# A change to a kernel

A Trainium2 kernel in raw Bass. Each change is traced through the code before it is run; then its result is given, and at the end why.

## The inputs

From the reference program:

~~~python
kernel_name = 'mk_vit_tower_cls_d2_tok_img4096_r4_eeacc0'
~~~

The reference program's inputs, by name, type and shape:

~~~text
x: float32 [32, 128, 64, 2]
cls_tok: float32 [1, 1, 1024]
L0_tok_log_dt: float32 [128, 2]
L0_tok_Lambda: float32 [64, 2]
L0_attn_Wqk_w: float32 [256, 1024]
L0_attn_Wqk_b: float32 [256]
L0_attn_Wv_w: float32 [128, 1024]
L0_attn_Wv_b: float32 [128]
L0_attn_Wo_w: float32 [1024, 128]
L0_attn_Wo_b: float32 [1024]
L0_ffn_W_org: float32 [1024, 1024]
L0_ffn_lora_down: float32 [8, 1024, 64]
L0_ffn_lora_up: float32 [8, 64, 1024]
L0_ffn_lora_keys: float32 [8, 128]
L0_ffn_Wq: float32 [128, 1024]
L1_attn_eta: float32 [1]
L1_ffn_gamma: float32 [1024]
L1_ffn_beta: float32 [1024]
L1_ffn_w1: float32 [1024, 1024]
L1_ffn_b1: float32 [1024]
L1_ffn_w3: float32 [1024, 1024]
L1_ffn_b3: float32 [1024]
~~~

## The kernel

This version passes the check below. Parts that the changes do not touch are left out, as marked.

~~~python
from contextlib import ExitStack
import math
import concourse.bass as bass
from concourse import mybir
F32 = mybir.dt.float32
BF16 = mybir.dt.bfloat16
I32 = mybir.dt.int32
F16 = mybir.dt.float16
ALU = mybir.AluOpType
ACT = mybir.ActivationFunctionType
X = mybir.AxisListType.X
P = 128
B, T, N, D = 32, 128, 64, 1024
KT = D // P
HEADS, HD = 8, 16
KEYS = T + 1
EXPERTS, RANK = 8, 64
RT = EXPERTS * RANK // P
LN_EPS = 1e-5
MAGIC = 12582912.0
QMAX = 127.0
CHUNKS, WIDTH = 4, 256
GROUP = 8
# ... lines 24 to 26 left out
X_SCALE, W_TOP, U_SCALE = 256.0, 32000.0, 2.0 ** -10
# ... lines 28 to 36 left out
        if name not in self.found:
            self.found[name] = self.nc.alloc_semaphore(f"{self.phase}_{name}")
        return self.found[name]
def after(eng, sem, count):
    if not isinstance(count, int) or count > 0:
        eng.wait_ge(sem, count)
def capped(count):
# ... lines 44 to 62 stand in the diff
        def sb(name, shape, dt=F32):
            return ctx.enter_context(nc.sbuf_tensor(name, shape, dt))
        def ps(name, shape):
            return ctx.enter_context(nc.psum_tensor(name, shape, F32))
        W = sb("tok_w", [P, T, B])
        Wswap = sb("tok_wswap", [P, T, B])
        A1 = sb("tok_a1", [P, T, CHUNKS])
# ... lines 70 to 74 left out
        with ExitStack() as sub:
            def tmp(name, shape, dt=F32):
                return sub.enter_context(nc.sbuf_tensor(name, shape, dt))
# ... lines 78 to 91 left out
            pt = [sub.enter_context(nc.psum_tensor(f"tok_pt{i}", [P, 4, T], F32)) for i in range(2)]
            sub_s = Sems(nc, sub, "toks")
            with nc.Block() as block:
# ... lines 95 to 115 left out
                def _(pe):
                    pe.wait_ge(sub_s["ident"], 2)
                    pe.wait_ge(sub_s["xn"], 64)
                    for j in range(16):
# ... lines 120 to 123 left out
                        src = (xn if j < 8 else xs)
# ... lines 125 to 153 left out
                    def go(ins):
                        count[0] += 1
                        ins.then_inc(sub_s["dve"], 1)
                        dve.wait_ge(sub_s["dve"], count[0])
# ... lines 158 to 246 left out
        stage = [sb(f"tok_st{i}", [P, GROUP, WIDTH]) for i in range(2)]
# ... lines 248 to 294 left out
                def exps(i, turn, odd):
                    act.wait_ge(s["arg"], i + 1)
                    act.activation(arg[odd][:], arg[odd][:], ACT.Exp).then_inc(s["exp"], 1)
# ... lines 298 to 317 left out
                def store(i, turn, odd):
                    sp.wait_ge(s["staged"], i + 1)
                    for a in range(CHUNKS):
                        sp.dma_start(x0_dram[:, bass.ds(i * GROUP, GROUP), a * WIDTH:(a + 1) * WIDTH],
                                     stage[odd][a * B:(a + 1) * B]).then_inc(s[f"stored{odd}"], 16)
# ... lines 323 to 325 left out
def transpose_tile(pe, out, src, ident, rows=P):
    for kt in range(KT):
        last = pe.transpose(out[:, kt, :rows], src[:, kt * P:(kt + 1) * P], ident[:rows, :rows])
    return last
def norm_stats(dve, s, tag, done, src, st, mv, ve, tick):
    rows = src.shape[0]
    dve.bn_stats(st[:rows, 0, :], src[:, 0:D // 2])
    dve.bn_stats(st[:rows, 1, :], src[:, D // 2:D]).then_inc(s[tag + "_bn"], 1)
    dve.wait_ge(s[tag + "_bn"], done + 1)
    finish_stats(dve, s, tag, done, st, mv, ve, tick, rows)
def finish_stats(dve, s, tag, done, st, mv, ve, tick, rows=P):
# ... lines 337 to 339 left out
    dve.tensor_scalar(ve[:rows, :], mv[:rows, 1:2], LN_EPS, None, ALU.add).then_inc(s[tag + "_ve"], 1)
class Chain:
    def __init__(self, eng, sem):
        self.eng, self.sem, self.count = eng, sem, 0
# ... lines 344 to 347 left out
def weight_phase(nc, w, ident, dram):
    with ExitStack() as ctx:
        s = Sems(nc, ctx, "wt")
        def sb(name, shape, dt=F32):
            return ctx.enter_context(nc.sbuf_tensor(name, shape, dt))
        flat = [sb(f"wt_flat{i}", [P, D]) for i in range(5)]
        small = sb("wt_keys", [EXPERTS, P])
# ... lines 355 to 357 left out
        sc = {m: sb(f"wt_sc{m}", [P, 1]) for m in ("w1", "w3")}
# ... lines 359 to 365 left out
        tiles = [(dram["wqk"].rearrange("(h c) d -> h c d", c=2)[:, 0, :], w["wq"]),
                 (dram["wqk"].rearrange("(h c) d -> h c d", c=2)[:, 1, :], w["wk"]),
                 (dram["wv"], w["wv"]), (dram["wrouter"], w["wrouter"]),
                 (dram["wo"].rearrange("(t p) h -> p t h", p=P), w["wo"])]
        with nc.Block() as block:
            @block.sync
            def _(sp):
                def load(i, turn, odd):
                    after(sp, s["org_t"], i - 1)
                    after(sp, s["w3_q"], i - 1)
                    rows = bass.ds(i * P, P)
                    for m in ("org", "w1", "w3"):
                        sp.dma_start(raw[m, odd][:], dram[m][rows, :]).then_inc(s[f"raw{odd}"], 16)
# ... lines 379 to 476 left out
def attend_phase(nc, w, ident, carried, dram):
    with ExitStack() as ctx:
        def sb(name, shape, dt=F32):
            return ctx.enter_context(nc.sbuf_tensor("at_" + name, shape, dt))
        def ps(name, shape):
            return ctx.enter_context(nc.psum_tensor("at_" + name, shape, F32))
        SC = HD ** 0.5 * HEADS ** 0.5
        bo = sb("bo", [P, D])
        bv = sb("bv", [P, HEADS, HD])
        bqk = sb("bqk", [P, 2])
        mask = sb("mask", [P, HEADS])
        mhalf = sb("mhalf", [P, 1])
        qc = sb("qc", [P, 1])
        kc = sb("kc", [P, 1])
        vc = sb("vc", [P, HEADS, HD + 1])
        qcbd = sb("qcbd", [P, HEADS])
        kcbd = sb("kcbd", [P, HEADS])
        vall = sb("vall", [P, B, HD + 1, HEADS])
        sct = sb("sct", [P, B, HEADS])
        mean = sb("mean", [P, KT, B])
        st, mv, tick = sb("st", [P, 2, 6]), sb("mv", [P, 2]), sb("tick", [P, 1])
        ve, rstd = sb("ve", [P, 1]), sb("rstd", [P, 1])
        st1, mv1 = sb("st1", [P, 2, 6]), sb("mv1", [P, 2])
        ve1, rstd1 = sb("ve1", [P, 1]), sb("rstd1", [P, 1])
        ones = sb("ones", [P, 1])
# ... lines 502 to 511 stand in the diff
        qkv = ps("qkv", [P, 4, P])
        scores = ps("scores", [P, HEADS, P])
        small = ps("small", [P, 512])
        y = ps("y", [P, D])
# ... lines 516 to 521 stand in the diff
                    sp.dma_start(clsb[:], dram["cls"].rearrange("a b d -> (a b d)").partition_broadcast(P)).then_inc(s["cls"], 16)
                    sp.dma_start(bqk[:], dram["bqk"].rearrange("(h c) -> h c", c=2)).then_inc(s["in"], 16)
# ... lines 524 to 529 stand in the diff
                    pool.memset(mask[:], 1.0).then_inc(s["mask"], 1)
                    pool.wait_ge(s["mask"], 2)
                    pool.affine_select(out=mask[:], in_=mask[:], compare_op=ALU.is_ge, fill=0.0, base=0,
                                       pattern=[[-HD, HEADS]], channel_multiplier=1).then_inc(s["mask"], 1)
                    pool.wait_ge(s["mask"], 3)
                    pool.affine_select(out=mask[:], in_=mask[:], compare_op=ALU.is_ge, fill=0.0, base=HD - 1,
                                       pattern=[[HD, HEADS]], channel_multiplier=-1).then_inc(s["mask"], 1)
                    pool.wait_ge(s["ln_ve"], 1)
                    pool.tensor_tensor(rstd[:], ve[:], mhalf[:], ALU.pow).then_inc(s["rstd"], 1)
                @block.vector
                def _(dve):
# ... lines 541 to 550 left out
                    dve.tensor_scalar(xl[:], clsb[:], mv[:, 0:1], rstd[:], ALU.subtract, ALU.mult).then_inc(s["xl"], 1)
# ... lines 552 to 564 left out
                    dve.wait_ge(s["in"], 48)
                    dve.wait_ge(s["mask"], 4)
                    dve.wait_ge(s["ones"], 1)
                    dve.tensor_scalar(qc[:], qkv[:, 0, 0:1], bqk[:, 0:1], None, ALU.add)
                    dve.tensor_scalar(kc[:], qkv[:, 1, 0:1], bqk[:, 1:2], None, ALU.add)
                    dve.tensor_tensor(vc[:, :, 0:HD], qkv[:, 2, :].rearrange("p (h e) -> p h e", h=HEADS), bv[:],
                                      ALU.add).then_inc(s["c"], 1)
# ... lines 572 to 577 stand in the diff
                    pe.transpose(small[0:1, 0:P], wtop[:], ident[:]).then_inc(s["wrow"], 1)
                    pe.wait_ge(s["xl"], 1)
                    transpose_tile(pe, big, xl, ident).then_inc(s["t"], 1)
                    pe.wait_ge(s["wvec"], 1)
                    pe.matmul(small[:, 256:258], ones_row[:], wvec[:], start=True, stop=True).then_inc(s["wspread"], 1)
                    pe.wait_ge(s["xT"], 1)
                    for j, (name, swap) in enumerate((("wq", False), ("wk", False), ("wv", True))):
# ... lines 585 to 589 left out
                def _(act):
                    act.wait_ge(s["t"], 1)
                    act.activation(xT[:], big[:], ACT.Copy).then_inc(s["xT"], 1)
                    act.wait_ge(s["wscale"], 1)
                    act.activation(wpair[:, 0], w["wqkv"][:], ACT.Copy, scale=wscale[:, 0:1]).then_inc(s["whi"], 1)
        with ExitStack() as sub:
# ... lines 596 to 769 stand in the diff
                        dve.tensor_tensor(o2[:], small[:, 0:HEADS * (HD + 1)].rearrange("p (h e) -> p h e", h=HEADS),
                                          o1[:], ALU.add).then_inc(s["o2"], 1)
                        dve.wait_ge(s["o2"], b + 1)
                        dve.reciprocal(rs[:], o2[:, :, HD]).then_inc(s["rs"], 1)
# ... lines 774 to 832 stand in the diff
            s = Sems(nc, sub, "am")
            HB = T // HEADS
            z = sb2("z", [P, 2, KEYS])
            zs, zr = sb2("zs", [P, 2]), sb2("zr", [P, 2])
            ztop = sb2("ztop", [P, 2])
            ztmp = sb2("ztmp", [P, 2, KEYS])
            pc = sb2("pc", [P, 2, P])
# ... lines 840 to 847 left out
            x1c, t32 = (w["head"][:B, i, :] for i in range(2))
            xlc = sb2("xlc", [B, D])
            xlcT = sb2("xlcT", [P, KT, B])
            meanT = sb2("meanT", [P, KT, B])
            qr = sb2("qr", [P, B])
            sel = sb2("sel", [EXPERTS, RT, P])
# ... lines 854 to 860 stand in the diff
            top1, rtop = sb2("top1", [1, 3]), sb2("rtop", [1, 3])
            vec = sb2("vec", [1, 4])
            both, gdi, onesr = sb2("both", [1, 2]), sb2("gdi", [1, 1]), sb2("onesr", [1, P])
            with nc.Block() as block:
                @block.gpsimd
                def _(pool):
# ... lines 867 to 874 left out
                        pool.tensor_tensor(rstd[:B], ve[:B], mhalf[:B], ALU.pow).then_inc(s["rstd"], 1)
# ... lines 876 to 885 left out
                def _(pe):
# ... lines 887 to 910 left out
                    for half in range(2):
                        cols = slice(half * 512, half * 512 + 512)
# ... lines 913 to 926 left out
                    def base(half):
                        cols = slice(half * 512, half * 512 + 512)
# ... lines 929 to 946 left out
                    for half in range(2):
                        cols = slice(half * 512, half * 512 + 512)
# ... lines 949 to 961 left out
                @block.scalar
                def _(act):
                    act.wait_ge(s["zc"], 1)
                    for t in range(2):
                        last = act.activation(z[:, t, :], ztmp[:, t, :], ACT.Exp, accum_out=zs[:, t:t + 1])
                    last.then_inc(s["ze"], 1)
# ... lines 968 to 974 stand in the diff
                @block.vector
                def _(dve):
                    go = Chain(dve, s["dve"])
                    def largest(n):
                        first, end = FFN_PARTS[n]
                        dve.tensor_reduce(top[:, n:n + 1], w["raw"][:, first:end, :].rearrange("p s d -> p (s d)"),
# ... lines 981 to 999 left out
                    dve.tensor_copy(pcc[:].rearrange("p t r -> p (t r)"), y[0:1, 0:2 * P]).then_inc(s["pc"], 1)
# ... lines 1001 to 1035 left out
                    dve.tensor_copy(tick[:], ones[:]).then_inc(s["top"], 1)
# ... lines 1037 to 1062 left out
                    dve.tensor_copy(carried["scale"][:], scores[:, 4, 0:4])
def split_phase(nc, w, ident, carried, xc_dram):
    with ExitStack() as ctx:
        s = Sems(nc, ctx, "sp")
        def sb(name, shape, dt=F32):
            return ctx.enter_context(nc.sbuf_tensor("sp_" + name, shape, dt))
        scale = carried["scale"]
# ... lines 1070 to 1097 left out
def last_phase(nc, w, ident, carried, dram):
    with ExitStack() as ctx:
        def sb(name, shape, dt=F32):
            return ctx.enter_context(nc.sbuf_tensor("tw_" + name, shape, dt))
        def ps(name, shape, dt=F32):
            return ctx.enter_context(nc.psum_tensor("tw_" + name, shape, dt))
        rows = {n: sb("row_" + n, [P, D]) for n in ("gamma", "beta", "b1", "b3")}
        eta = sb("eta", [P, 1])
        mhalf = sb("mhalf", [P, 1])
        x1 = [sb(f"x1_{i}", [P, D]) for i in range(2)]
# ... lines 1108 to 1111 left out
        xT = [w["spare"][:, 0, :].bitcast(F16).rearrange("p (s k) -> p s k", k=P), sb("xT", [P, 2 * KT, P], F16)[:]]
# ... lines 1113 to 1118 left out
        qT, q2T = sb("qT", [P, KT, P], BF16), sb("q2T", [P, KT, P], BF16)
        st, mv, tick = sb("st", [P, 2, 6]), sb("mv", [P, 2]), sb("tick", [P, 1])
        st3, mv3 = sb("st3", [P, 2, 6]), sb("mv3", [P, 2])
        (ve, rstd, rp1, nbm, v3, s3, am, sx, inv, am2, sx2, inv2, low, rsum, rinv, es, gc) = (
            sb(n, [P, 1]) for n in ("ve", "rstd", "rp1", "nbm", "v3", "s3", "am", "sx", "inv", "am2", "sx2",
                                    "inv2", "low", "rsum", "rinv", "es", "gc"))
# ... lines 1125 to 1131 left out
        sums, pcc = sb("sums", [1, B]), sb("pcc", [1, B])
# ... lines 1133 to 1139 left out
        pt, turns = gram[:, 0:P], ubank[:].rearrange("p a b -> p (a b)")
# ... lines 1141 to 1168 left out
                    def load(b, turn, odd):
                        after(sp, s["x2_1"], b - 1)
                        sp.dma_start(x1[odd][:], dram["x1"][b]).then_inc(s[f"x1_{odd}"], 16)
# ... lines 1172 to 1192 left out
                    def store(b, turn, odd):
                        sp.wait_ge(s["o"], b + 1)
                        sp.dma_start(dram["out"][b, 1:, :] if isinstance(b, int) else
                                     dram["out"][bass.ds(b, 1), 1:, :].rearrange("a t d -> (a t) d"),
                                     ob[:]).then_inc(s["stored"], 16)
# ... lines 1198 to 1214 left out
                        def stage(b, turn, odd):
                            after(pe, s[f"x2_{half}"], b)
                            cols = slice(half * 512, half * 512 + 512)
                            for kt in range(first, end):
                                hi, lo = (w["pair"][:, kt, k, cols] for k in range(2))
                                pe.matmul(y[:, cols], xT[odd][:, kt, :], hi, start=(kt == 0), stop=False)
                                pe.matmul(y[:, cols], xT[odd][:, kt, :], lo, start=False, stop=False)
                                pe.matmul(y[:, cols], xT[odd][:, KT + kt, :], hi, start=False, stop=False)
# ... lines 1223 to 1242 left out
                    def turn_p(b, turn, odd):
                        pe.wait_ge(s["prob"], b + 1)
                        pe.wait_ge(s["pc3"], b + 1)
                        pe.wait_ge(s["um"], capped(b + 2))
                        pe.transpose(pt, prob[:, 0:P], ident[:]).then_inc(s["pt"], 1)
                        pe.transpose(turns[0:3, 0:P], pc3[:], ident[:])
                        pe.transpose(turns[0:1, P:2 * P], gc[:], ident[:]).then_inc(s["rowt"], 1)
# ... lines 1250 to 1297 left out
                    def high(b, turn, odd):
                        act.wait_ge(s["xm"], b + 1)
                        after(act, s["readt"], b)
                        after(act, s["xmT"], 16 * b)
                        act.activation(xmh, xm[:], ACT.Copy).then_inc(s["xmh"], 1)
# ... lines 1303 to 1310 left out
                    def exps(b, turn, odd):
                        act.activation(warm[:, 1:2], warm[:, 2:3], ACT.Exp)
                        act.wait_ge(s["low"], b + 1)
                        after(act, s["es"], b)
                        act.activation(prob[:], gram[:, 0:KEYS], ACT.Exp, bias=low[:], scale=-X_SCALE ** -2,
                                       accum_out=rsum[:])\
                           .then_inc(s["prob"], 1)
# ... lines 1318 to 1321 left out
                    def p_out(b, turn, odd):
                        act.wait_ge(s["pt"], b + 1)
                        act.activation(pTh[:], pt, ACT.Copy, scale=P_SCALE).then_inc(s["pTh"], 1)
# ... lines 1325 to 1345 left out
                        pool.tensor_tensor(rstd[:], ve[:], mhalf[:], ALU.pow).then_inc(s["rstd"], 1)
# ... lines 1347 to 1453 left out
                            dve.scalar_tensor_tensor(x2[:, cols], y[:, cols], carried["scale"][:, 3:4], x1[odd][:, cols],
                                                     ALU.mult, ALU.add).then_inc(s[f"x2_{half}"], 1)
# ... lines 1456 to 1556 left out
def tower_program(nc, x, cls_tok, log_dt, lam, wqk, bqk, wv, bv, wo, bo, worg, down, up, keys, wq, eta,
# ... lines 1558 to 1562 left out
    with ExitStack() as ctx:
        def sb(name, shape, dt=F32):
            return ctx.enter_context(nc.sbuf_tensor(name, shape, dt))
        ident = sb("ident", [P, P])
# ... lines 1567 to 1611 left out
~~~

## The check

Each version is built for the chip and then run in the instruction-level simulator with its race detector on. The run must end, and the outputs must be finite and agree with the reference within bounds. A version can fail by a data race, a semaphore race, a deadlock, NaN or inf, wrong values, a read of memory that it has not written, or a refusal by the build. The simulator fills memory that was never written with NaN and refuses most reads of bytes that still belong to an earlier tile. The race detector takes semaphore waits and drains, with what follows from them, as order. Queue order serves between TensorE's matmuls and transposes, except in the row-tile case below; on another engine it does not order a compute instruction's write after an earlier compute instruction's read, whatever the distance. It also counts as data races, when nothing orders them, two engines on one PSUM bank and 32-partition quadrant, reads included; two matmuls from different row tiles of one tiling mode into one bank and quadrant; and two Pool instructions in which different Q7 cores both read or both write the same 16 partitions, the cores being counted from each operand's start partition. A wait on an engine's compute instruction covers its earlier compute instructions. Most reads of SBUF or PSUM bytes last written under another tensor's name are refused, padding included.

## Change 1, to the kernel above

~~~diff
--- before.py
+++ after.py
@@ -44,19 +44,19 @@
     return min(count, B) if isinstance(count, int) else count
 def spread(ap, axis, shape):
     return ap.unsqueeze(axis).to_broadcast(shape)
-def pipeline(eng, stages, head, tail, total=B):
+def pipeline(eng, stages, head, tail, total=B, unroll=2):
     offsets = [offset for _, offset in stages]
-    def step(turn, odd, static):
+    def step(turn, k, static):
         for stage, offset in stages:
-            if not static or 0 <= 2 * turn + odd + offset < total:
-                stage(2 * turn + odd + offset, turn + (odd + offset) // 2, (odd + offset) % 2)
+            if not static or 0 <= unroll * turn + k + offset < total:
+                stage(unroll * turn + k + offset, turn + (k + offset) // unroll, (k + offset) % unroll)
     for i in range(-max(offsets), head):
-        step(i // 2, i % 2, True)
-    with eng.Fori(head // 2, tail // 2) as turn:
-        step(turn, 0, False)
-        step(turn, 1, False)
+        step(i // unroll, i % unroll, True)
+    with eng.Fori(head // unroll, tail // unroll) as turn:
+        for k in range(unroll):
+            step(turn, k, False)
     for i in range(tail, total - min(offsets)):
-        step(i // 2, i % 2, True)
+        step(i // unroll, i % unroll, True)
 def token_phase(nc, x, log_dt, lam_in, x0_dram, ident):
     with ExitStack() as ctx:
         s = Sems(nc, ctx, "tok")
@@ -502,10 +502,11 @@
         xl = sb("xl", [P, D])
         xT = sb("xT", [P, KT, P])
         pair16 = xT[:].rearrange("p a b -> p (a b)").bitcast(F16).rearrange("p (k a b) -> p k a b", k=2, a=KT)
-        xTh, xTl = pair16[:, 0], pair16[:, 1]
+        eo, kus, kb = sb("eo", [P, 2]), sb("kus", [P, 2]), sb("kb", [P, 2])
+        bo3, ones3 = sb("bo3", [3, D], BF16), sb("ones3", [3, P], BF16)
         wpair = sb("wpair", [P, 2, 3, KT, P], F16)
         unscale = sb("unscale", [P, 1])
-        mone, nb1 = sb("mone", [P, 1]), sb("nb1", [P, 1])
+        mone = sb("mone", [P, 1])
         wtop, wm, wvec = sb("wtop", [P, 1]), sb("wm", [1, 1]), sb("wvec", [1, 2])
         ones_row, wscale = sb("ones_row", [1, P]), sb("wscale", [P, 2])
         big = ps("big", [P, KT, P])
@@ -516,6 +517,8 @@
         with ExitStack() as sub:
             s = Sems(nc, sub, "ac")
             clsb = sub.enter_context(nc.sbuf_tensor("at_clsb", [P, D], F32))
+            piece = sub.enter_context(nc.sbuf_tensor("at_piece", [1, 3, D], BF16))
+            rest = sub.enter_context(nc.sbuf_tensor("at_rest", [1, D], F32))
             with nc.Block() as block:
                 @block.sync
                 def _(sp):
@@ -524,6 +527,10 @@
                     sp.dma_start(bv[:].rearrange("p h e -> p (h e)"), dram["bv"].partition_broadcast(P)).then_inc(s["in"], 16)
                     sp.dma_start(bo[:], dram["bo"].partition_broadcast(P)).then_inc(s["in"], 16)
                     sp.wait_ge(s["in"], 48)
+                    sp.wait_ge(s["pieces"], 1)
+                    for k in range(3):
+                        sp.dma_start(bo3[k:k + 1, :], piece[:, k, :]).then_inc(s["bo3"], 16)
+                    sp.wait_ge(s["bo3"], 48)
                 @block.gpsimd
                 def _(pool):
                     pool.memset(mhalf[:], -0.5).then_inc(s["mask"], 1)
@@ -572,6 +579,15 @@
                     dve.wait_ge(s["c"], 1)
                     dve.tensor_scalar(qcbd[:], mask[:], qc[:], None, ALU.mult)
                     dve.tensor_scalar(kcbd[:], mask[:], kc[:], None, ALU.mult)
+                    dve.memset(ones3[:], 1.0)
+                    go(dve.tensor_reduce(eo[:], mask[:].rearrange("p (a b) -> p b a", b=2), X, ALU.add))
+                    dve.tensor_scalar(kus[:], eo[:], unscale[:], None, ALU.mult)
+                    dve.tensor_scalar(kb[:], eo[:], bqk[:, 1:2], None, ALU.mult)
+                    go(dve.tensor_copy(piece[:, 0, :], bo[0:1, :]))
+                    go(dve.tensor_tensor(rest[:], bo[0:1, :], piece[:, 0, :], ALU.subtract))
+                    go(dve.tensor_copy(piece[:, 1, :], rest[:]))
+                    go(dve.tensor_tensor(rest[:], rest[:], piece[:, 1, :], ALU.subtract))
+                    dve.tensor_copy(piece[:, 2, :], rest[:]).then_inc(s["pieces"], 1)
                 @block.tensor
                 def _(pe):
                     pe.wait_ge(s["wtop"], 1)
@@ -596,174 +612,209 @@
             def sb2(name, shape, dt=F32):
                 return sub.enter_context(nc.sbuf_tensor("at_" + name, shape, dt))
             s = Sems(nc, sub, "at")
-            x0, xb = ([w["down"][:, 4 * n + 2 * i:4 * n + 2 * i + 2, :].rearrange("p a b -> p (a b)") for i in range(2)]
-                      for n in range(2))
+            RING = 4
+            x0 = [w["down"][:, 2 * k:2 * k + 2, :].rearrange("p a b -> p (a b)") for k in range(RING)]
             x1 = [w["up"][:, i, :] for i in range(2)]
             xl1 = w["up"][:, 2, :]
-            kbd = w["up"][:, 3, :].rearrange("p (h k) -> p h k", h=HEADS)
+            xp = w["up"][:, 3, :].bitcast(F16)
+            xh, xlow = xp[:, 0:D], xp[:, D:2 * D]
+            xTh, xTl = pair16[:, 0], pair16[:, 1]
             p = [sb2(f"p_{i}", [P, HEADS, KEYS]) for i in range(2)]
-            qT, kT = sb2("qT", [P, P]), sb2("kT", [P, P])
-            top, top2 = sb2("top", [P, HEADS]), sb2("top2", [P, HEADS])
+            qT = sb2("qT", [P, P])
+            kEO = sb2("kEO", [P, 2, P])
+            top, top2, ntop = sb2("top", [P, HEADS]), sb2("top2", [P, HEADS]), sb2("ntop", [P, HEADS])
             pT = sb2("pT", [P, HEADS, P])
             o1, o2 = sb2("o1", [P, HEADS, HD + 1]), sb2("o2", [P, HEADS, HD + 1])
             rs, rstd8 = sb2("rs", [P, HEADS]), sb2("rstd8", [P, 1])
             rstd18 = sb2("rstd18", [P, 1])
             xl1h, xl1l = ([w["head"][:, i, :].bitcast(F16)[:, k * D:(k + 1) * D] for i in range(2)] for k in range(2))
             ones16 = sb2("ones16", [P, 1], F16)
-            nb0, xscale = sb2("nb0", [P, 1]), sb2("xscale", [P, 1])
+            nb0, nb1 = sb2("nb0", [P, 1]), sb2("nb1", [P, 1])
             ao, aoT = sb2("ao", [P, P]), sb2("aoT", [P, P])
+            def stats(dve, tag, done, src, st, mv, ve):
+                dve.bn_stats(st[:, 0, :], src[:, 0:D // 2])
+                dve.bn_stats(st[:, 1, :], src[:, D // 2:D]).then_inc(s[tag + "_bn"], 1)
+                dve.wait_ge(s[tag + "_bn"], done + 1)
+                dve.memset(tick[:], 0.0)
+                dve.bn_aggr(mv[:], st[:]).then_inc(s[tag + "_mv"], 1)
+                dve.wait_ge(s[tag + "_mv"], done + 1)
+                dve.tensor_scalar(ve[:], mv[:, 1:2], LN_EPS, X_SCALE ** -2, ALU.add, ALU.mult).then_inc(s[tag + "_ve"], 1)
             with nc.Block() as block:
                 @block.sync
                 def _(sp):
-                    def load(b, turn, odd):
-                        after(sp, s["xl"], b - 1)
-                        after(sp, s["xb"], b - 1)
-                        sp.dma_start(x0[odd][:], dram["x0"][b]).then_inc(s[f"x0_{odd}"], 16)
-                    def store(b, turn, odd):
+                    def load(b, turn, k):
+                        after(sp, s["x1"], b - 3)
+                        sp.dma_start(x0[k][:], dram["x0"][b]).then_inc(s[f"x0_{k}"], 16)
+                    def turn_h(b, turn, k):
+                        sp.wait_ge(s["ones16"], 1)
+                        sp.wait_ge(s["xh"], b + 1)
+                        after(sp, s["qkv"], b)
+                        sp.dma_start_transpose(xTh, xh).then_inc(s["xTh"], 16)
+                    def turn_l(b, turn, k):
+                        sp.wait_ge(s["ones16"], 1)
+                        sp.wait_ge(s["xlow"], b + 1)
+                        sp.dma_start_transpose(xTl, xlow).then_inc(s["xTl"], 16)
+                    def store(b, turn, k):
                         sp.wait_ge(s["x1"], b + 1)
-                        sp.dma_start(dram["x1"][b], x1[odd][:]).then_inc(s[f"stored{odd}"], 16)
-                    def store_pair(b, turn, odd):
+                        sp.dma_start(dram["x1"][b], x1[k % 2][:]).then_inc(s[f"stored{k % 2}"], 16)
+                    def store_pair(b, turn, k):
                         sp.wait_ge(s["xl1l"], b + 1)
-                        sp.dma_start(dram["xp"][b], w["head"][:, odd, :].bitcast(F16)).then_inc(s[f"paired{odd}"], 16)
-                    pipeline(sp, [(load, 2), (store_pair, -3), (store, -2)], 6, 28)
+                        sp.dma_start(dram["xp"][b], w["head"][:, k % 2, :].bitcast(F16)).then_inc(s[f"paired{k % 2}"], 16)
+                    pipeline(sp, [(store, -2), (load, 2), (turn_h, 1), (turn_l, 1), (store_pair, -2)], 8, 28, unroll=RING)
                     for odd in range(2):
                         sp.wait_ge(s[f"stored{odd}"], 16 * (B // 2))
                         sp.wait_ge(s[f"paired{odd}"], 16 * (B // 2))
                 @block.tensor
                 def _(pe):
-                    def turn_x(b, turn, odd):
-                        pe.wait_ge(s["xl"], b + 1)
-                        after(pe, s["pT"], b - 1)
-                        transpose_tile(pe, big, xl, ident).then_inc(s["t"], 1)
-                    def values(b, turn, odd):
+                    def project(b, turn, k):
+                        pe.wait_ge(s["xTh"], 16 * (b + 1))
+                        pe.wait_ge(s["xTl"], 16 * (b + 1))
+                        after(pe, s["kv"], b)
+                        after(pe, s["mean"], b - 3)
+                        for j, swap in enumerate((False, False, True)):
+                            for kt in range(KT):
+                                wh, wl = wpair[:, 0, j, kt, :], wpair[:, 1, j, kt, :]
+                                xhi, xlo = xTh[:, kt, :], xTl[:, kt, :]
+                                products = ((xhi, wh), (xhi, wl), (xlo, wh)) if swap else ((wh, xhi), (wh, xlo), (wl, xhi))
+                                for n, (l, r) in enumerate(products):
+                                    last = pe.matmul(qkv[:, j, :], l, r, start=(kt == 0 and n == 0),
+                                                     stop=(kt == KT - 1 and n == 2))
+                        last.then_inc(s["qkv"], 1)
+                    def turn_p(b, turn, k):
+                        pe.wait_ge(s["p"], b + 1)
+                        after(pe, s["pT"], b)
+                        for h in range(HEADS):
+                            last = pe.transpose(big[:, h, :], p[k % 2][:, h, 0:P], ident[:])
+                        last.then_inc(s["pt"], 1)
+                    def score(b, turn, k):
+                        pe.wait_ge(s["kv"], b + 1)
+                        after(pe, s["p"], b)
+                        for part in range(2):
+                            for parity in range(2):
+                                for g in (part, part + 2):
+                                    rows = slice(32 * g, 32 * g + 32)
+                                    last = pe.matmul(scores[:, 2 * g + parity, :], qT[rows, :], kEO[rows, parity, :],
+                                                     start=True, stop=True)
+                            if part == 0:
+                                pe.matmul(small[:, 256:256 + HEADS], qT[:], kcbd[:], start=True, stop=True)
+                            else:
+                                last.then_inc(s["s"], 1)
+                                for parity in range(2):
+                                    last = pe.matmul(small[:, 264:264 + HEADS], kEO[:, parity, :], qcbd[:], start=(parity == 0),
+                                                     stop=(parity == 1))
+                                last.then_inc(s["sc"], 1)
+                    def values(b, turn, k):
                         pe.wait_ge(s["pT"], b + 1)
                         for h in range(HEADS):
                             last = pe.matmul(small[:, h * (HD + 1):(h + 1) * (HD + 1)], pT[:, h, :],
                                              vall[:, bass.ds(b, 1), :, h].rearrange("p a e -> p (a e)"),
                                              start=True, stop=True)
                         last.then_inc(s["pv"], 1)
-                    def project(b, turn, odd):
-                        pe.wait_ge(s["xT"], b + 1)
-                        after(pe, s["kv"], b)
-                        after(pe, s["mean"], b - 3)
-                        for j, swap in enumerate((False, False, True)):
-                            for kt in range(KT):
-                                wh, wl = wpair[:, 0, j, kt, :], wpair[:, 1, j, kt, :]
-                                xh, xlow = xTh[:, kt, :], xTl[:, kt, :]
-                                products = ((xh, wh), (xh, wl), (xlow, wh)) if swap else ((wh, xh), (wh, xlow), (wl, xh))
-                                for n, (l, r) in enumerate(products):
-                                    last = pe.matmul(qkv[:, j, :], l, r, start=(kt == 0 and n == 0),
-                                                     stop=(kt == KT - 1 and n == 2))
-                        last.then_inc(s["qkv"], 1)
-                    def turn_o(b, turn, odd):
-                        pe.wait_ge(s["ao"], b + 1)
-                        after(pe, s["mean"], b - 2)
-                        pe.transpose(qkv[:, 3, :], ao[:], ident[:]).then_inc(s["aot"], 1)
-                    def mean_x(b, turn, odd):
+                    def mean_x(b, turn, k):
                         pe.wait_ge(s["xl1l"], b + 1)
-                        after(pe, s["mean"], b)
-                        pe.wait_ge(s["aoT"], capped(b + 3))
+                        pe.wait_ge(s["kv"], capped(b + 4))
                         for kt in range(KT):
                             cols = slice(kt * P, (kt + 1) * P)
-                            pe.matmul(qkv[:, 3, kt:kt + 1], xl1h[odd][:, cols], ones16[:], start=True, stop=False)
-                            last = pe.matmul(qkv[:, 3, kt:kt + 1], xl1l[odd][:, cols], ones16[:], start=False, stop=True)
+                            pe.matmul(qkv[:, 3, kt:kt + 1], xl1h[k % 2][:, cols], ones16[:], start=True, stop=False)
+                            last = pe.matmul(qkv[:, 3, kt:kt + 1], xl1l[k % 2][:, cols], ones16[:], start=False, stop=True)
                         last.then_inc(s["meant"], 1)
-                    def score(b, turn, odd):
-                        after(pe, s["sm1"], b)
-                        for half in range(2):
-                            pe.wait_ge(s[f"kbd{half}"], b + 1)
-                            heads = slice(half * 4, half * 4 + 4)
-                            pe.matmul(scores[:, heads, :], qT[:], kbd[:, heads, :], start=True, stop=True)\
-                              .then_inc(s[f"s{half}"], 1)
-                        after(pe, s["o2"], b)
-                        pe.matmul(small[:, 256:256 + HEADS], qT[:], kcbd[:], start=True, stop=True)
-                        last = pe.matmul(small[:, 264:264 + HEADS], kT[:], qcbd[:], start=True, stop=True)
-                        last.then_inc(s["sc"], 1)
-                    def out_project(b, turn, odd):
+                    def turn_o(b, turn, k):
+                        pe.wait_ge(s["ao"], b + 1)
+                        after(pe, s["x1"], b)
+                        pe.transpose(y[:, 0:P], ao[:], ident[:]).then_inc(s["aot"], 1)
+                    def out_project(b, turn, k):
                         pe.wait_ge(s["aoT"], b + 1)
-                        after(pe, s["x1"], b)
                         for half in range(2):
                             cols = slice(half * 512, half * 512 + 512)
-                            last = pe.matmul(y[:, cols], aoT[:], w["wo"][:, cols], start=True, stop=True)
+                            pe.matmul(y[:, cols], aoT[:], w["wo"][:, cols], start=True, stop=False)
+                            last = pe.matmul(y[:, cols], ones3[:], bo3[:, cols], start=False, stop=True)
                         last.then_inc(s["y"], 1)
-                    def turn_p(b, turn, odd):
-                        pe.wait_ge(s["xT"], capped(b + 2))
-                        for h in range(HEADS):
-                            if h % 4 == 0:
-                                pe.wait_ge(s[f"p{h // 4}"], b + 1)
-                            last = pe.transpose(big[:, h, :], p[odd][:, h, 0:P], ident[:])
-                        last.then_inc(s["pt"], 1)
                     pe.wait_ge(s["ones16"], 1)
-                    pipeline(pe, [(project, 0), (values, -1), (score, 0), (turn_o, -1), (turn_x, 1), (mean_x, -3),
-                                  (out_project, -1), (turn_p, 0)], 6, 28)
+                    pipeline(pe, [(project, 0), (turn_p, -1), (score, 0), (values, -1), (mean_x, -3), (turn_o, -1),
+                                  (out_project, -1)], 8, 28, unroll=RING)
                 @block.scalar
                 def _(act):
-                    def x_out(b, turn, odd):
-                        act.wait_ge(s["t"], b + 1)
-                        act.activation(xTh, big[:], ACT.Copy).then_inc(s["xTh"], 1)
-                    def norm_x(b, turn, odd):
+                    def norm_x(b, turn, k):
                         act.wait_ge(s["nb0"], b + 1)
-                        after(act, s["t"], b)
-                        act.activation(xl[:], x0[odd][:], ACT.Identity, bias=nb0[:], scale=rstd8[:]).then_inc(s["xl"], 1)
-                    def norm_1(b, turn, odd):
+                        after(act, s["xlow"], b)
+                        act.activation(xl[:], x0[k][:], ACT.Identity, bias=nb0[:], scale=rstd8[:]).then_inc(s["xl"], 1)
+                    def high(b, turn, k):
+                        act.wait_ge(s["xl"], b + 1)
+                        after(act, s["xTh"], 16 * b)
+                        act.activation(xh, xl[:], ACT.Copy).then_inc(s["xh"], 1)
+                    def p_out(b, turn, k):
+                        act.wait_ge(s["pt"], b + 1)
+                        after(act, s["pv"], b)
+                        act.activation(pT[:], big[:], ACT.Copy).then_inc(s["pT"], 1)
+                    def norm_1(b, turn, k):
                         act.wait_ge(s["nb1"], b + 1)
                         after(act, s["xl1l"], b)
-                        act.activation(xl1[:], x1[odd][:], ACT.Identity, bias=nb1[:], scale=rstd18[:]).then_inc(s["xl1"], 1)
-                    def high_1(b, turn, odd):
+                        act.activation(xl1[:], x1[k % 2][:], ACT.Identity, bias=nb1[:], scale=rstd18[:]).then_inc(s["xl1"], 1)
+                    def high_1(b, turn, k):
                         act.wait_ge(s["xl1"], b + 1)
                         after(act, s["meant"], b - 1)
-                        after(act, s[f"paired{odd}"], 16 * turn)
-                        act.activation(xl1h[odd], xl1[:], ACT.Copy).then_inc(s["xl1h"], 1)
-                    def o_out(b, turn, odd):
+                        after(act, s[f"paired{k % 2}"], 32 * turn + 16 * (k // 2))
+                        act.activation(xl1h[k % 2], xl1[:], ACT.Copy).then_inc(s["xl1h"], 1)
+                    def o_out(b, turn, k):
                         act.wait_ge(s["aot"], b + 1)
-                        act.activation(aoT[:], qkv[:, 3, :], ACT.Copy).then_inc(s["aoT"], 1)
-                    def exps(b, turn, odd):
-                        for half in range(2):
-                            act.wait_ge(s[f"sm{half}"], b + 1)
-                            heads = slice(half * 4, half * 4 + 4)
-                            act.activation(p[odd][:, heads, :], p[odd][:, heads, :], ACT.Exp).then_inc(s[f"p{half}"], 1)
-                    def p_out(b, turn, odd):
-                        act.wait_ge(s["pt"], b + 1)
-                        act.activation(pT[:], big[:], ACT.Copy).then_inc(s["pT"], 1)
-                    pipeline(act, [(norm_x, 1), (norm_1, -2), (high_1, -2), (o_out, -1), (x_out, 1), (exps, 0), (p_out, 0)], 6, 28)
+                        act.activation(aoT[:], y[:, 0:P], ACT.Copy).then_inc(s["aoT"], 1)
+                    def exps(b, turn, k):
+                        act.wait_ge(s["ntop"], b + 1)
+                        act.activation(p[k % 2][:, :, T], p[k % 2][:, :, T], ACT.Exp).then_inc(s["pc"], 1)
+                        for h in range(HEADS):
+                            last = act.activation(p[k % 2][:, h, 0:P], scores[:, h, :], ACT.Exp, bias=ntop[:, h:h + 1])
+                        last.then_inc(s["p"], 1)
+                    pipeline(act, [(norm_x, 1), (high, 1), (p_out, -1), (norm_1, -2), (high_1, -2), (o_out, -1), (exps, 0)],
+                             8, 28, unroll=RING)
                 @block.gpsimd
                 def _(pool):
-                    def pow0(b, turn, odd):
+                    def pow1(b, turn, k):
+                        pool.wait_ge(s["l1_ve"], b + 1)
+                        after(pool, s["xl1"], b)
+                        pool.tensor_tensor(rstd18[:], ve1[:], mhalf[:], ALU.pow).then_inc(s["rstd18"], 1)
+                        pool.wait_ge(s["rstd18"], b + 1)
+                        pool.tensor_tensor(nb1[:], mv1[:, 0:1], rstd18[:], ALU.mult).then_inc(s["nb1p"], 1)
+                        pool.wait_ge(s["nb1p"], b + 1)
+                        pool.tensor_tensor(nb1[:], nb1[:], mone[:], ALU.mult).then_inc(s["nb1"], 1)
+                    def low_1(b, turn, k):
+                        pool.wait_ge(s["xl1h"], b + 1)
+                        pool.tensor_tensor(xl1l[k % 2], xl1, xl1h[k % 2], ALU.subtract).then_inc(s["xl1l"], 1)
+                    def pow0(b, turn, k):
                         pool.wait_ge(s["ln_ve"], b + 1)
                         after(pool, s["xl"], b)
-                        pool.tensor_tensor(rstd[:], ve[:], mhalf[:], ALU.pow).then_inc(s["rstd"], 1)
-                        pool.wait_ge(s["rstd"], b + 1)
-                        pool.tensor_tensor(rstd8[:], rstd[:], xscale[:], ALU.mult).then_inc(s["rstd8"], 1)
+                        pool.tensor_tensor(rstd8[:], ve[:], mhalf[:], ALU.pow).then_inc(s["rstd8"], 1)
                         pool.wait_ge(s["rstd8"], b + 1)
                         pool.tensor_tensor(nb0[:], mv[:, 0:1], rstd8[:], ALU.mult).then_inc(s["nb0p"], 1)
                         pool.wait_ge(s["nb0p"], b + 1)
                         pool.tensor_tensor(nb0[:], nb0[:], mone[:], ALU.mult).then_inc(s["nb0"], 1)
-                    def pow1(b, turn, odd):
-                        pool.wait_ge(s["l1_ve"], b + 1)
-                        after(pool, s["xl1"], b)
-                        pool.tensor_tensor(rstd1[:], ve1[:], mhalf[:], ALU.pow).then_inc(s["rstd1"], 1)
-                        pool.wait_ge(s["rstd1"], b + 1)
-                        pool.tensor_tensor(rstd18[:], rstd1[:], xscale[:], ALU.mult).then_inc(s["rstd18"], 1)
-                        pool.wait_ge(s["rstd18"], b + 1)
-                        pool.tensor_tensor(nb1[:], mv1[:, 0:1], rstd18[:], ALU.mult).then_inc(s["nb1p"], 1)
-                        pool.wait_ge(s["nb1p"], b + 1)
-                        pool.tensor_tensor(nb1[:], nb1[:], mone[:], ALU.mult).then_inc(s["nb1"], 1)
-                    def low_1(b, turn, odd):
-                        pool.wait_ge(s["xl1h"], b + 1)
-                        pool.tensor_tensor(xl1l[odd], xl1, xl1h[odd], ALU.subtract).then_inc(s["xl1l"], 1)
-                    def bias(b, turn, odd):
-                        pool.wait_ge(s[f"x0_{odd}"], 16 * (turn + 1))
-                        after(pool, s["x1"], b - 1)
-                        pool.tensor_tensor(xb[odd][:], x0[odd][:], bo[:], ALU.add).then_inc(s["xb"], 1)
-                    pool.memset(xscale[:], X_SCALE).then_inc(s["xscale"], 1)
-                    pool.wait_ge(s["xscale"], 1)
-                    pipeline(pool, [(pow0, 1), (pow1, -2), (bias, 0), (low_1, -2)], 6, 28)
+                    pipeline(pool, [(pow1, -2), (low_1, -2), (pow0, 2)], 8, 28, unroll=RING)
                 @block.vector
                 def _(dve):
                     dve.memset(ones16[:], 1.0).then_inc(s["ones16"], 1)
-                    def norm_o(b, turn, odd):
-                        dve.wait_ge(s["p1"], b + 1)
-                        dve.tensor_tensor(o1[:], spread(p[odd][:, :, T], 2, [P, HEADS, HD + 1]), vc[:],
+                    def residual(b, turn, k):
+                        dve.wait_ge(s["y"], b + 1)
+                        after(dve, s[f"stored{k % 2}"], 32 * turn + 16 * (k // 2))
+                        dve.tensor_tensor(x1[k % 2][:], y[:], x0[k][:], ALU.add).then_inc(s["x1"], 1)
+                        dve.wait_ge(s["x1"], b + 1)
+                        after(dve, s["nb1"], b)
+                        stats(dve, "l1", b, x1[k % 2], st1, mv1, ve1)
+                    def keys(b, turn, k):
+                        dve.wait_ge(s["qkv"], b + 1)
+                        after(dve, s["sc"], b)
+                        dve.tensor_scalar(qT[:], qkv[:, 0, :], unscale[:], bqk[:, 0:1], ALU.mult, ALU.add)
+                        for parity in range(2):
+                            dve.tensor_scalar(kEO[:, parity, :], qkv[:, 1, :], kus[:, parity:parity + 1],
+                                              kb[:, parity:parity + 1], ALU.mult, ALU.add)
+                        dve.scalar_tensor_tensor(vall[:, bass.ds(b, 1), 0:HD, :].rearrange("p a e h -> p h (a e)"),
+                                                 qkv[:, 2, :].rearrange("p (h e) -> p h e", h=HEADS), unscale[:], bv[:],
+                                                 ALU.mult, ALU.add).then_inc(s["kv"], 1)
+                    def x_low(b, turn, k):
+                        dve.wait_ge(s["xh"], b + 1)
+                        after(dve, s["xTl"], 16 * b)
+                        dve.tensor_tensor(xlow, xl[:], xh, ALU.subtract).then_inc(s["xlow"], 1)
+                    def norm_o(b, turn, k):
+                        dve.wait_ge(s["pc"], b + 1)
+                        dve.tensor_tensor(o1[:], spread(p[k % 2][:, :, T], 2, [P, HEADS, HD + 1]), vc[:],
                                           ALU.mult).then_inc(s["o1"], 1)
                         dve.wait_ge(s["pv"], b + 1)
                         dve.wait_ge(s["o1"], b + 1)
@@ -774,59 +825,29 @@
                         dve.wait_ge(s["rs"], b + 1)
                         dve.scalar_tensor_tensor(ao[:].rearrange("p (h e) -> p h e", h=HEADS), o2[:, :, 0:HD], 1.0 / SC,
                                                  spread(rs[:], 2, [P, HEADS, HD]), ALU.mult, ALU.mult).then_inc(s["ao"], 1)
-                    def keys(b, turn, odd):
-                        dve.wait_ge(s["qkv"], b + 1)
-                        dve.tensor_scalar(kT[:], qkv[:, 1, :], unscale[:], bqk[:, 1:2], ALU.mult, ALU.add).then_inc(s["kT"], 1)
-                        dve.tensor_scalar(qT[:], qkv[:, 0, :], unscale[:], bqk[:, 0:1], ALU.mult, ALU.add)
-                        dve.wait_ge(s["kT"], b + 1)
-                        full = [P, HEADS // 2, P]
-                        for half in range(2):
-                            heads = slice(half * 4, half * 4 + 4)
-                            dve.tensor_tensor(kbd[:, heads, :], spread(kT[:], 1, full), spread(mask[:, heads], 2, full),
-                                              ALU.mult).then_inc(s[f"kbd{half}"], 1)
-                        dve.scalar_tensor_tensor(vall[:, bass.ds(b, 1), 0:HD, :].rearrange("p a e h -> p h (a e)"),
-                                                 qkv[:, 2, :].rearrange("p (h e) -> p h e", h=HEADS), unscale[:], bv[:],
-                                                 ALU.mult, ALU.add).then_inc(s["kv"], 1)
-                    def mean_out(b, turn, odd):
+                    def softmax(b, turn, k):
+                        dve.wait_ge(s["s"], b + 1)
+                        dve.tensor_reduce(top[:, 0:4], scores[:, 0:4, :], X, ALU.max)
+                        dve.tensor_reduce(top[:, 4:8], scores[:, 4:8, :], X, ALU.max).then_inc(s["top"], 1)
+                        dve.wait_ge(s["sc"], b + 1)
+                        dve.tensor_scalar(sct[:, bass.ds(b, 1), :].rearrange("p a h -> p (a h)"),
+                                          small[:, 264:264 + HEADS], 1.0, None, ALU.mult)
+                        dve.wait_ge(s["top"], b + 1)
+                        dve.tensor_tensor(top2[:], small[:, 256:256 + HEADS], top[:], ALU.max).then_inc(s["top2"], 1)
+                        dve.wait_ge(s["top2"], b + 1)
+                        after(dve, s["p"], b)
+                        dve.tensor_tensor(p[k % 2][:, :, T], small[:, 256:256 + HEADS], top2[:], ALU.subtract).then_inc(s["spc"], 1)
+                        dve.tensor_scalar(ntop[:], top2[:], -1.0, None, ALU.mult).then_inc(s["ntop"], 1)
+                    def norm_a(b, turn, k):
+                        dve.wait_ge(s[f"x0_{k}"], 16 * (turn + 1))
+                        after(dve, s["nb0"], b)
+                        stats(dve, "ln", b, x0[k], st, mv, ve)
+                    def mean_out(b, turn, k):
                         dve.wait_ge(s["meant"], b + 1)
                         dve.tensor_scalar(mean[:, :, bass.ds(b, 1)], qkv[:, 3, 0:KT].unsqueeze(2), 1.0 / X_SCALE, None, ALU.mult)\
                            .then_inc(s["mean"], 1)
-                    def softmax(b, turn, odd):
-                        for half in range(2):
-                            dve.wait_ge(s[f"s{half}"], b + 1)
-                            heads = slice(half * 4, half * 4 + 4)
-                            last = dve.tensor_reduce(top[:, heads], scores[:, heads, :], X, ALU.max)
-                        last.then_inc(s["top"], 1)
-                        dve.wait_ge(s["top"], b + 1)
-                        dve.wait_ge(s["sc"], b + 1)
-                        dve.tensor_tensor(top2[:], small[:, 256:256 + HEADS], top[:], ALU.max).then_inc(s["top2"], 1)
-                        dve.tensor_scalar(sct[:, bass.ds(b, 1), :].rearrange("p a h -> p (a h)"),
-                                          small[:, 264:264 + HEADS], 1.0, None, ALU.mult)
-                        dve.wait_ge(s["top2"], b + 1)
-                        after(dve, s["pt"], b - 1)
-                        dve.tensor_tensor(p[odd][:, :, T], small[:, 256:256 + HEADS], top2[:], ALU.subtract)
-                        for half in range(2):
-                            heads = slice(half * 4, half * 4 + 4)
-                            dve.tensor_tensor(p[odd][:, heads, 0:P], scores[:, heads, :],
-                                              spread(top2[:, heads], 2, [P, HEADS // 2, P]), ALU.subtract)\
-                               .then_inc(s[f"sm{half}"], 1)
-                    def norm_a(b, turn, odd):
-                        dve.wait_ge(s[f"x0_{odd}"], 16 * (turn + 1))
-                        after(dve, s["nb0"], b)
-                        norm_stats(dve, s, "ln", b, x0[odd][:], st, mv, ve, tick)
-                    def residual(b, turn, odd):
-                        dve.wait_ge(s["y"], b + 1)
-                        dve.wait_ge(s["xb"], b + 1)
-                        after(dve, s[f"stored{odd}"], 16 * turn)
-                        dve.tensor_tensor(x1[odd][:], y[:], xb[odd][:], ALU.add).then_inc(s["x1"], 1)
-                        dve.wait_ge(s["x1"], b + 1)
-                        after(dve, s["nb1"], b)
-                        norm_stats(dve, s, "l1", b, x1[odd][:], st1, mv1, ve1, tick)
-                    def x_low(b, turn, odd):
-                        dve.wait_ge(s["xTh"], b + 1)
-                        dve.tensor_tensor(xTl, big[:], xTh, ALU.subtract).then_inc(s["xT"], 1)
-                    pipeline(dve, [(norm_a, 1), (residual, -2), (keys, 0), (norm_o, -1),
-                                   (softmax, 0), (x_low, 1), (mean_out, -3)], 6, 28)
+                    pipeline(dve, [(residual, -2), (keys, 0), (x_low, 1), (norm_o, -1), (softmax, 0), (norm_a, 2),
+                                   (mean_out, -3)], 8, 28, unroll=RING)
         with ExitStack() as sub:
             def sb2(name, shape, dt=F32):
                 return sub.enter_context(nc.sbuf_tensor("am_" + name, shape, dt))
@@ -854,7 +875,7 @@
             sr, er, nr = sb2("sr", [B, EXPERTS]), sb2("er", [B, EXPERTS]), sb2("nr", [B, 1])
             esum, einv = sb2("esum", [B, 1]), sb2("einv", [B, 1])
             cT = sb2("cT", [EXPERTS, B])
-            uc, ucrow = sb2("uc", [P, RT, B]), sb2("ucrow", [B, RT, P])
+            uc, ucrow = sb2("uc", [P, RT, B]), xl[:B, 0:RT * P].rearrange("b (j p) -> b j p", j=RT)
             mean2, g32 = sb2("m2", [B, 1]), sb2("g32", [B, 1])
             m8 = small
             top = sb2("top", [P, 3])
@@ -968,7 +989,7 @@
                     act.wait_ge(s["xlct"], 1)
                     act.activation(xlcT[:], big[:, :, 0:B], ACT.Copy).then_inc(s["xlcT"], 1)
                     act.wait_ge(s["ucr"], 1)
-                    act.activation(ucrow[:], scores[:B, 0:RT, :], ACT.Copy).then_inc(s["ucrow"], 1)
+                    act.activation(ucrow, scores[:B, 0:RT, :], ACT.Copy).then_inc(s["ucrow"], 1)
                     act.wait_ge(s["nr"], 1)
                     act.activation(er[:], sr[:], ACT.Exp, bias=nr[:], scale=128.0 ** -0.5, accum_out=esum[:])\
                        .then_inc(s["ee"], 1)
~~~

### Trace

1. Hunks in order.
 - `pipeline` gains `unroll`; index, turn and slot use it.
 - New `eo`, `kus`, `kb`, `bo3`, `ones3`; `nb1` and the `xTh`/`xTl` names move.
 - "ac" block: `piece`, `rest`, semaphores `pieces` and `bo3`; DVE builds parity masks and three BF16 pieces of `bo`.
 - "at" block: `x0` becomes four slots in `w["down"]`; `xh`/`xlow` sit in `w["up"][:, 3]`; `xl` is turned by SP transposes; scores use 32-row tiles with `kEO`; the exponential reads PSUM; `mean_x` waits on `kv` where it waited on `mean` and `aoT`; every stage list is reordered.
 - "am": `ucrow` becomes a view of `xl[:B]`.

2. `pipeline` with 4, head 8, tail 28. Static steps run to 7, `Fori(2, 7)` covers steps 8 to 27, and static steps from 28 finish. For k=3, offset 2: index 4·turn+5, turn+1, slot 1, which agree. The default of 2 gives the old arithmetic.

3. Bias pieces. `bo`, `bv` and `bqk` make `in` 48, which DVE awaits. `go(...)` follows each piece that is read next; the last carries `pieces`. SP then makes three 16-increments and waits for 48 inside the block. `ones3` and `bo3` are both BF16 on partitions 0 to 2, so the second matmul of `out_project` is a legal K=3 product, added to the `start=True` one in each bank. The body of `go` in this block is left out.

4. Does a reused `x0` slot lose a reader? `load(4)` waits `x1` ≥ 1, the residual of image 0, which follows `norm_a(0)` on DVE and `norm_x(0)` through xl, projection and y. Ordered. `stored` counts: `residual(6)`, turn 1, k=2, waits 32+16=48, the stores of images 0, 2 and 4. Correct. `x1[k % 2]` against `norm_1(b-2)`: `y` of b follows `o_out(b)`, which ACT issues in step b+1 after `norm_1(b-1)`. Covered.

5. The transposes. Both use SP, so there is one transposing stream; the Trainium skill's DMA page warns only of two streams. The data are 2-byte and land in SBUF. `turn_h(b)` waits `qkv` ≥ b, so `project(b-1)` has read both halves; `turn_l` follows on the same sequencer. `high(b)` waits `xTh` 16·b, and `norm_x(b)` already awaited `x_low(b-1)`, the other reader of `xh`. Closed.

6. Row tiles. `scores` spans two banks: heads 0 to 3 and 4 to 7. Part 0 issues g=0 (bank 0) and g=2 (bank 1); part 1 issues g=1 and g=3. Do g=0 and g=1 race on bank 0? The full K=128 matmul into `small[:, 256:264]` stands between the parts, and queue order serves on each side of it. The K=128 matmuls into `small[:, 264:272]` separate one image from the next. Closed on the check's terms.

7. `small`, one bank. `score(i)` waits `p` ≥ i, hence `ntop` of i-1 and everything DVE issued before it, including `norm_o(i-2)`. `softmax(i)` reads `small` after `norm_o(i-1)` awaited `pv` ≥ i, so `values(i-1)` is finished. `norm_o(i-1)`'s own reads precede `score(i+1)`. Closed.

8. `top2`: does its new write overtake the old `ntop` read? DVE waits its own `ln_bn` in the following `norm_a`, or `x1` in the next `residual` at the tail. Closed. Cyclic waiting: in step i `project(i)` needs SP step i-1, `keys(i)` then frees `score(i)`, `p_out(i-1)` needs `turn_p(i-1)`, and `norm_o(i-1)` needs `values(i-1)`; no stage needs a later one.

9. `qkv` is [P, 4, P] F32, 2048 bytes, one bank. PE writes it in `project` and `mean_x`; DVE reads it in `keys` and `mean_out`. The old `mean_x(b)` had `after(pe, s["mean"], b)`, which ordered it after `mean_out(b-1)`. Now it has `pe.wait_ge(s["kv"], capped(b + 4))`. Does that cover `mean_out(b-1)`?
 - DVE runs `mean_out(b-1)` at the end of step b+2. The `kv` count b+4 comes from `keys(b+3)` in step b+3, later on the same queue.
 - b=10: `kv` ≥ 14 is `keys(13)` in step 13; `mean_out(9)` is in step 12. Covered.
 - b=28: `kv` ≥ 32 is `keys(31)` in step 31; `mean_out(27)` is in step 30. Covered.
 - b=29: `capped(33)` is 32, still `keys(31)` in step 31. `mean_out(28)` stands last in that same step 31, after `keys(31)`. Not covered.

10. Does another wait order `mean_x(29)` after `mean_out(28)`? PE step 32 is `turn_p(31)`, `values(31)`, `mean_x(29)`, `turn_o(31)`, `out_project(31)`.
 - `turn_p(31)` needs `p` ≥ 32, from `ntop` in `softmax(31)`, which DVE issues before `mean_out(28)`.
 - `values(31)` needs `pT` 32, from `p_out(31)`, whose inputs are `pt` and `pv`, PE's own.
 - `xl1l` ≥ 30 goes back through `low_1(29)`, `high_1(29)`, `norm_1(29)` and `nb1` to `residual(29)`, first in DVE step 31.
 - `project` with its `mean` wait ended at 31, which asked only for 28, that is `mean_out(27)`.
 - `turn_o(31)`, with the `ao` and `x1` waits from DVE step 32, comes after `mean_x(29)`.
 So nothing orders DVE's read of `qkv[:, 3, 0:KT]` for image 28 before PE's write of the same columns for image 29.

11. The pattern repeats: `mean_x(30)` in step 33 reaches back to `residual(30)` and `norm_o(31)` of DVE step 32, both before `mean_out(29)` at its end. `mean_x(31)` likewise misses `mean_out(30)`. The PSUM page of the Trainium skill says a TensorE write and a VectorE read of one bank and quadrant must be kept apart by a semaphore.

12. `ucrow`: 4·128 = 512 columns of `xl`, same tensor name, written by ACT before its readers, which are left out. Space growth in that part is a few hundred bytes.

13. Weighing: steps 2 to 8 close. The cap in the last three trips of `mean_x` leaves same-byte accesses by PE and DVE in one bank unordered, on every schedule as far as waits go. The forecast is a data race reported near the tail of the attention loop.

Verdict before the run: it fails with a data race (chance of passing: 9 in 100).

### Result

The version failed with a data race.

~~~text
PsumBankConflict: PSUM bank conflict (core 0): PE WRITE(at_scores) and the earlier PE WRITE(at_scores) both use PSUM bank 3, partitions 0-31, and nothing orders them: the earlier instruction is PE instruction #538 and engine PE is only synchronized with PE instructions through #535. PSUM collision: two Tensor Engine matmuls from different row tiles (stationary operands at SBUF partitions 0 and 32, tiling mode 32x128) write the same PSUM bank quadrant (partitions 0-127 and 0-127) without ordering. The PE array runs different row tiles of one tiling mode concurrently; on trn2 this is NRT error 1004 (PSUM_COLLISION) at 4 or more fp32 columns per matmul and silently wrong sums at 1-2 columns.
Prior Instruction I-2056 :  PE Matmult out=[dt.float32@at_scores_set+128:[[1024, 128], [1, 128]]] in=[dt.float32@at_kEO_set+128:[[256, 32], [1, 128]], dt.float32@at_qT_set:[[128, 32], [1, 128]]] start_tensor_calc=True stop_tensor_calc=True tile_size=(32, 128) tile_position=(0, 0) 
Current Instruction I-2059 :  PE Matmult out=[dt.float32@at_scores_set+256:[[1024, 128], [1, 128]]] in=[dt.float32@at_kEO_set+8192:[[256, 32], [1, 128]], dt.float32@at_qT_set+4096:[[128, 32], [1, 128]]] start_tensor_calc=True stop_tensor_calc=True tile_size=(32, 128) tile_position=(32, 0) 
~~~

## Trying a fix

I-2056 is part 0's `score` matmul for head 1, tile (0, 0), PE #538. I-2059 is part 1's for head 2, tile (32, 0). Both write bank 3, and PE is synchronized only through #535. The change's four 32-row tiles set this off: the K=128 product into `small` between the parts is no semaphore order, against step 6. One repair is a self-wait on part 0's last matmul; that covers banks 3 and 4. Images are already separated through `s`, `ntop` and `p`. A second slip, found in steps 9 to 11, is that `capped(b + 4)` stays at 32 for images 29 to 31, missing `mean_out(b-1)`. Restoring the `mean` wait in `mean_x` supplies that order; moving `mean_out` would disturb more.

~~~diff
--- before.py
+++ after.py
@@ -697,5 +697,7 @@
                                                      start=True, stop=True)
                             if part == 0:
+                                last.then_inc(s["spart"], 1)
                                 pe.matmul(small[:, 256:256 + HEADS], qT[:], kcbd[:], start=True, stop=True)
+                                pe.wait_ge(s["spart"], b + 1)
                             else:
                                 last.then_inc(s["s"], 1)
@@ -714,4 +716,5 @@
                         pe.wait_ge(s["xl1l"], b + 1)
                         pe.wait_ge(s["kv"], capped(b + 4))
+                        after(pe, s["mean"], b)
                         for kt in range(KT):
                             cols = slice(kt * P, (kt + 1) * P)
~~~

`spart` rises once per image, so `b + 1` puts every part 0 matmul before part 1, in both banks. `mean` ≥ b needs only `mean_out(b-1)` of the preceding step, whose `meant` PE has already issued, so neither wait closes a cycle. The costs are one more semaphore and two more waits. The first failure came early, so a hidden fault in the left-out parts, the transposes or the numerics remains the main risk. Chance of passing: 80 in 100.

The patched version passed the check.

The run confirms that with both waits the version passes the check; it was not run on a chip. The patch cures the fault: part 1 now starts after part 0's writes have completed. It rules out any overlap between the two parts and keeps the rest of the change. No run tested the `mean` wait alone, so the race it mends is recounted from the code, not proven by a message. For images up to 28 that wait repeats what `kv` already orders.

## Why change 1 failed

The deciding rule, from the check's text, is that queue order does not serve across row tiles of one tiling mode in one bank and quadrant. Before the change each half of the heads was one full-height matmul against the block-diagonal `kbd`, so no row tiles met. The PSUM page of the Trainium skill reports error 1004 for two writes from different row tiles of one tiling mode into one bank and quadrant, at four or more fp32 columns per matmul; whether a full-height matmul between them prevents that on a chip was not run here.

The trace in hindsight. The verdict was right but for a wrong cause: the trace blamed `mean_x` at the tail. Step 6 examined the deciding pair and closed it falsely with "queue order serves on each side of it". Its "K=128 matmuls into `small[:, 264:272]` separate one image from the next" is also false; the chain from `s` through `ntop` to the wait on `p` does that. Step 13's "steps 2 to 8 close" and its forecast of a report near the tail fall with it. In step 5 the word "only" is too narrow: a DMA transpose beside remote writes between cores is a hazard too, though no printed line issues a remote write.

Steps 9 to 11 hold on a recount, but no run showed that second race. The patched version mends it with `after(pe, s["mean"], b)`.

To carry over. When matmuls use row tiles of one tiling mode, list which row tiles write each PSUM bank and quadrant. Between different ones require a semaphore wait, a drain, or an order that follows from these; a full-height matmul between them does not count as order for this check.
